# A change to a kernel

A Trainium2 kernel in Tile. Each change is traced through the code before it is run; then its result is given, and at the end why.

## The inputs

The reference program's inputs, by name, type and shape:

~~~text
x: float32 [2, 256, 64, 64]
L0_conv_w_qkv: float32 [768, 256]
L0_conv_w_proj: float32 [256, 256]
L1_conv_g_w: float32 [256, 256]
L1_conv_g_b: float32 [256]
L1_conv_theta_w: float32 [64, 64]
L1_conv_theta_b: float32 [64]
L1_conv_phi_w: float32 [64, 192]
L1_conv_phi_b: float32 [64]
L1_conv_W_w: float32 [256, 256]
L1_conv_W_b: float32 [256]
L1_conv_bn_gamma: float32 [256]
L1_conv_bn_beta: float32 [256]
L1_conv_bn_mean: float32 [256]
L1_conv_bn_var: float32 [256]
~~~

## The kernel

This version passes the check below.

~~~python
import math
from contextlib import ExitStack
import concourse.bass as bass
import concourse.tile as tile
from concourse import mybir
from concourse._compat import with_exitstack
from concourse.masks import make_identity
F32 = mybir.dt.float32
BF16 = mybir.dt.bfloat16
AF = mybir.ActivationFunctionType
ALU = mybir.AluOpType
AX = mybir.AxisListType
B, C, HH, WW = 2, 256, 64, 64
N = HH * WW
HEADS, D = 8, 32
QH = 4
QUADS = HEADS // QH
CM = C // 4
M = N // 4
P = 128
NC = C // P
NB = 512
NI = N // NB
NJ = N // P
EPS = 1e-5
G_B, W_B, GAMMA, BETA, MEAN, VAR, THETA_B, PHI_B = 0, 2, 4, 6, 8, 10, 12, 13
NPAR = 14
@with_exitstack
def conv_attention(
    ctx: ExitStack,
    tc: tile.TileContext,
    x: bass.AP,
    wqk: bass.AP,
    wv: bass.AP,
    wproj: bass.AP,
    gw: bass.AP,
    ww: bass.AP,
    thetaw: bass.AP,
    phiw: bass.AP,
    params: bass.AP,
    out: bass.AP,
):
    nc = tc.nc
    scale = 1.0 / math.sqrt(D)
    ONES, TWOS = 6, 5
    const = ctx.enter_context(tc.tile_pool(name="const", bufs=1))
    big = ctx.enter_context(tc.tile_pool(name="big", bufs=1))
    xs = ctx.enter_context(tc.tile_pool(name="xs", bufs=1))
    qkv = ctx.enter_context(tc.tile_pool(name="qkv", bufs=2))
    work = ctx.enter_context(tc.tile_pool(name="work", bufs=2))
    probs = ctx.enter_context(tc.tile_pool(name="probs", bufs=1))
    ps_s = ctx.enter_context(tc.tile_pool(name="ps_s", bufs=2, space=bass.MemoryType.PSUM))
    spare = ctx.enter_context(
        tc.tile_pool(name="spare", bufs=2, space=bass.MemoryType.DRAM)
    )
    ps_m = ctx.enter_context(tc.tile_pool(name="ps_m", bufs=4, space=bass.MemoryType.PSUM))
    def scores(name):
        return ps_s.tile([P, 2, NB], F32, tag="s", name=name)
    def scratch(name):
        return ps_m.tile([P, NB], F32, tag="m", name=name)
    def single(name):
        return probs.tile([P, 2, NB], F32, tag="one", name=name, bufs=ONES)
    def double(name):
        return probs.tile([P, 2, 2, NB], F32, tag="two", name=name, bufs=TWOS)
    wqk_sb = const.tile([P, NC, QUADS, 2, P], F32, name="wqk_sb")
    wv_sb = const.tile([P, NC, C], F32, name="wv_sb")
    par = const.tile([P, NPAR], F32, name="par")
    def load_x(b, i, t):
        nc.sync.dma_start(
            out=t, in_=x[b].rearrange("(o p) n -> p o n", p=P)[:, :, bass.ts(i, NB)]
        )
        return t
    nc.scalar.dma_start(out=wqk_sb, in_=wqk.rearrange("(o p) a t m -> p o a t m", p=P))
    nc.scalar.dma_start(out=wv_sb, in_=wv.rearrange("(o p) m -> p o m", p=P))
    nc.scalar.dma_start(out=par, in_=params)
    def late_weights(b):
        t = xs.tile([P, NC, NB], F32, tag="x", name=f"weights_{b}")
        project_w = t[:, 0, :].rearrange("p (c m) -> p c m", c=NC)
        phi_w = t[:, 1, :C].rearrange("p (c m) -> p c m", c=NC)
        theta_w = t[:CM, 1, C : C + 2 * CM]
        nc.sync.dma_start(out=project_w, in_=wproj.rearrange("(o p) m -> p o m", p=P))
        nc.sync.dma_start(out=theta_w, in_=thetaw)
        nc.sync.dma_start(out=phi_w[CM:P, 0, :], in_=phiw[0 : P - CM, :])
        nc.sync.dma_start(out=phi_w[:, 1, :], in_=phiw[P - CM :, :])
        return project_w, theta_w, phi_w
    ident = work.tile([P, P], F32, tag="r", name="ident", bufs=1)
    make_identity(nc, ident)
    ident_b = const.tile([P, P], BF16, name="ident_b")
    nc.vector.tensor_copy(ident_b, ident)
    ones = const.tile([P, P], F32, name="ones")
    nc.gpsimd.memset(ones, 1.0)
    ones_b = const.tile([P, P], BF16, name="ones_b")
    nc.vector.tensor_copy(ones_b, ones)
    bn_scale = const.tile([P, NC], F32, name="bn_scale")
    bn_shift = const.tile([P, NC], F32, name="bn_shift")
    nc.vector.tensor_scalar_add(bn_scale, par[:, VAR : VAR + NC], EPS)
    nc.scalar.activation(bn_scale, bn_scale, AF.Sqrt)
    nc.scalar.activation(bn_shift, bn_scale, AF.Exp)
    nc.vector.reciprocal(bn_scale, bn_scale)
    nc.vector.tensor_mul(bn_scale, bn_scale, par[:, GAMMA : GAMMA + NC])
    nc.vector.tensor_sub(bn_shift, par[:, W_B : W_B + NC], par[:, MEAN : MEAN + NC])
    nc.vector.tensor_mul(bn_shift, bn_shift, bn_scale)
    nc.vector.tensor_add(bn_shift, bn_shift, par[:, BETA : BETA + NC])
    t = const.tile([P, NB // P, QH, D], BF16, name="terms")
    nc.gpsimd.memset(t, 0.0)
    def negate(name, neg):
        rest = work.tile([P, NB // P, QH], F32, tag="rest", name=f"rest_{name}")
        nc.gpsimd.tensor_copy(t[:, :, :, 0], neg)
        nc.gpsimd.tensor_sub(rest, neg, t[:, :, :, 0])
        nc.gpsimd.tensor_copy(t[:, :, :, 1], rest)
        nc.gpsimd.tensor_sub(rest, rest, t[:, :, :, 1])
        nc.gpsimd.tensor_copy(t[:, :, :, 2], rest)
        def rows():
            pt = scratch(f"pt_{name}")
            for j in range(NB // P):
                nc.tensor.matmul(
                    pt[:, bass.ts(j, P)],
                    t[:, j].rearrange("p h d -> p (h d)"),
                    ident_b,
                    start=True,
                    stop=True,
                )
            to = work.tile([P, NB], BF16, tag="rows", name=f"rows_{name}")
            nc.scalar.copy(to, pt)
            return to
        return rows
    QUAD = [(b, qd) for b in range(B) for qd in range(QUADS)]
    q, k, v, kd = {}, {}, {}, {}
    held = {}
    def make(what, n, i):
        b, qd = QUAD[n]
        if (b, i) not in held:
            name = f"x_{what}_{n}_{i}"
            held.clear()
            held[b, i] = load_x(b, i, xs.tile([P, NC, NB], F32, tag="x", name=name))
        xc = held[b, i]
        name = f"{what}_{b}_{qd}_{i}"
        pq = scratch(name)
        if what == "v":
            if i == 0:
                v[n] = qkv.tile([P, NJ, QH, D], F32, tag="v", name=f"v_{n}")
            for j in range(NB // P):
                for c in range(NC):
                    nc.tensor.matmul(
                        pq[:, bass.ts(j, P)],
                        xc[:, c, bass.ts(j, P)],
                        wv_sb[:, c, bass.ts(qd, P)],
                        start=(c == 0),
                        stop=(c == NC - 1),
                    )
                if j % 2 == 1:
                    yield
            nc.scalar.copy(v[n][:, bass.ts(i, NB // P)].rearrange("p j h d -> p (j h d)"), pq)
            return
        for c in range(NC):
            nc.tensor.matmul(
                pq,
                wqk_sb[:, c, qd, 0 if what == "q" else 1, :],
                xc[:, c, :],
                start=(c == 0),
                stop=(c == NC - 1),
            )
            yield
        if what == "q":
            to = q[n, i] = qkv.tile([P, NB], F32, tag="q", name=f"q_{n}_{i}", bufs=3)
        else:
            if i == 0:
                k[n] = qkv.tile([P, N], F32, tag="k", name=f"k_{n}")
            to = k[n][:, bass.ts(i, NB)]
        nc.scalar.copy(to, pq)
        if what == "k" and i % 2 == 0 and i > 0 and n == 0:
            between(n, i // 2 - 1)
        if what == "k" and i == NI - 1 and n == 0:
            rounds(n)
        if what == "k" and i % 2 == 1 and n == 0:
            if i == 1:
                kd[n] = qkv.tile([P, NI // 4, NB], F32, tag="kd", name=f"kd_{n}")
            differences(n, i // 2, (kd[n] if i < NI // 2 else last_kd)[:, i // 2 % (NI // 4), :])
        elif what == "k" and i == NI // 2 - 1:
            kd[n] = qkv.tile([P, NI // 4, NB], F32, tag="kd", name=f"kd_{n}")
            for c in range(2):
                differences(n, c, kd[n][:, c, :])
    last_kd = const.tile([P, NI // 4, NB], F32, name="last_kd")
    def differences(n, c, to):
        two = k[n][:, bass.ts(c, 2 * NB)]
        nc.gpsimd.tensor_sub(to, two[:, NB:], two[:, :NB])
    mid_kd = const.tile([P, NI // 2 - 1, NB], F32, name="mid_kd")
    turn_kd = const.tile([P, NB // P - 1, P], F32, name="turn_kd")
    def between(n, c):
        two = k[n][:, NB * (2 * c + 1) : NB * (2 * c + 3)]
        nc.gpsimd.tensor_sub(mid_kd[:, c, :], two[:, NB:], two[:, :NB])
    def rounds(n):
        nc.gpsimd.tensor_sub(
            turn_kd,
            k[n][:, P:NB].rearrange("p (a n) -> p a n", n=P),
            k[n][:, N - NB : N - P].rearrange("p (a n) -> p a n", n=P),
        )
    def renew(i, j, n):
        if (i, j) == (NI - 1, NJ - 6):
            between(n + 1, 0)
        elif (i, j) == (NI - 1, NJ - 4):
            between(n + 1, 1)
        elif (i, j) == (NI - 1, NJ - 2):
            differences(n + 1, 2, last_kd[:, 0, :])
            between(n + 1, 2)
        elif (i, j) == (0, 0):
            differences(n, 3, last_kd[:, 1, :])
        elif (i, j) == (0, 2):
            rounds(n)
    def during(n, i):
        if i < NI - 2:
            return [("q", n, i + 2), ("k", n + 1, i), ("v", n + 1, i)]
        if i == NI - 2:
            return [("k", n + 1, i), ("k", n + 1, i + 1), ("q", n + 1, 0)]
        return [("v", n + 1, i - 1), ("v", n + 1, i), ("q", n + 1, 1)]
    reduced, cut = None, None
    LEAST = -3.4028234663852886e38
    part = const.tile([P, NB // P, QH, NI], F32, name="part")
    nc.vector.memset(part, LEAST)
    def product(n, i, g, h, keys, ps=None):
        if ps is None:
            ps = scratch(f"ps_{n}_{i}_{g}_{h}")
        nc.tensor.matmul(
            ps,
            q[n, i][bass.ts(h, D), bass.ts(g, P)],
            keys[bass.ts(h, D), :],
            start=True,
            stop=True,
        )
        return ps
    def plain(n, i, g, h, j):
        nonlocal reduced
        ps = product(n, i, g, h, k[n][:, bass.ts(j, NB)])
        reduced = nc.vector.tensor_reduce(part[:, g, h, j : j + 1], ps, AX.X, ALU.max)
    def pair(n, i, g, h, jp):
        nonlocal cut
        ps = product(n, i, g, h, (kd[n] if jp < NI // 4 else last_kd)[:, jp % (NI // 4), :])
        over = work.tile([P, NB], F32, tag="over", name=f"over_{n}_{i}_{g}_{h}")
        cut = nc.scalar.activation(over, ps, AF.Relu)
        yield
        joint(product(n, i, g, h, k[n][:, bass.ts(2 * jp, NB)]), over, g, h, jp)
        yield
    def joint(ps, over, g, h, jp):
        nonlocal reduced
        reduced = nc.vector.tensor_tensor_reduce(
            out=ps,
            in0=ps,
            in1=over,
            scale=1.0,
            scalar=LEAST,
            op0=ALU.add,
            op1=ALU.max,
            accum_out=part[:, g, h, 2 * jp : 2 * jp + 1],
        )
    def first_block():
        order = [(jp, g) for jp in range(NI // 2) for g in range(NB // P)]
        over = {}
        for slot in range(2 * len(order) + 1):
            todo = []
            for two, at in ((0, slot), (2, slot - 1)):
                if not 0 <= at < 2 * len(order):
                    continue
                jp, g = order[at // 2]
                if two == 0 and at % 2 == 0:
                    t = double(f"over_{jp}_{g}")
                    over[at // 2] = t.rearrange("p a b n -> p (a b) n")
                s = scores(f"ps_{jp}_{g}_{at % 2}") if two else None
                if at % 2 == 0:
                    keys = (kd[0] if jp < NI // 4 else last_kd)[:, jp % (NI // 4), :]
                else:
                    keys = k[0][:, bass.ts(2 * jp, NB)]
                for h in (two, two + 1):
                    ps = product(0, 0, g, h, keys, s[:, h - 2, :] if two else None)
                    todo.append((ps, over[at // 2][:, h, :], g, h, jp, at % 2))
            for ps, o, g, h, jp, second in todo:
                if second:
                    joint(ps, o, g, h, jp)
                else:
                    nc.scalar.activation(o, ps, AF.Relu)
            yield
    G = NB // P
    def of_head(n, i, h):
        chunks = 0 if h < 2 else NI // 2 if i == 0 and n > 0 else NI
        pairs = [(g, jp) for jp in range(chunks // 2) for g in range(G)]
        plains = [(g, j) for g in range(G) for j in range(chunks, NI)]
        if h == 3:
            if not plains:
                g, jp = pairs.pop()
                plains = [(g, 2 * jp), (g, 2 * jp + 1)]
            plain(n, i, plains[0][0], h, plains[0][1])
            plains = plains[1:]
            yield
        for x in pairs:
            yield from pair(n, i, x[0], h, x[1])
        for x in plains:
            plain(n, i, x[0], h, x[1])
            yield
    def maxima(n, i):
        if (n, i) == (0, 0):
            yield from first_block()
        else:
            heads = [of_head(n, i, h) for h in range(QH)]
            for step in range(G * NI):
                for two in (0, 1), ((2, 3) if step % 2 == 0 else (3, 2)):
                    for h in two:
                        next(heads[h])
                    yield
        neg = work.tile([P, NB // P, QH], F32, tag="neg", name=f"neg_{n}_{i}")
        nc.vector.tensor_reduce(neg, part, AX.X, ALU.max, negate=True)
        rows.append(negate(f"{n}_{i}", neg))
        if i == 0 and n > 0:
            nc.vector.memset(part[:, :, 2:, :], LEAST)
    rows = []
    def all_maxima():
        for n in range(len(QUAD)):
            for i in range(NI):
                yield from maxima(n, i)
    maxes = all_maxima()
    def advance(steps, n=1):
        for _ in range(n):
            next(steps, None)
    seen = set()
    def make_rows():
        for i, r in enumerate(rows):
            if callable(r):
                if i in seen:
                    rows[i] = r()
                seen.add(i)
    def attend(b, y):
        class Block:
            def __init__(self, qd, i):
                self.n, self.qd, self.i = QUAD.index((b, qd)), qd, i
                self.name = f"{b}_{qd}_{i}"
                self.rows = self.n * NI + i
                self.num = y[:, qd, bass.ts(i, NB)]
                self.sums = {}
                self.last = []
        def keys(j):
            return j % NI * (NB // P) + j // NI
        def score(s, pair, blk, j):
            c, a = j % NI, j // NI
            if j == 0:
                kj = k[blk.n][:, :P]
            elif c == 0:
                kj = turn_kd[:, a - 1, :]
            else:
                made = mid_kd if c % 2 == 0 else kd[blk.n] if c < NI // 2 else last_kd
                at = c // 2 - 1 if c % 2 == 0 else c // 2 % 2
                kj = made[:, at, bass.ts(a, P)]
            for t in range(2):
                h = 2 * pair + t
                nc.tensor.matmul(
                    s[:, t, :],
                    kj[bass.ts(h, D), :],
                    q[blk.n, blk.i][bass.ts(h, D), :],
                    start=False,
                    stop=True,
                    skip_group_check=j > 0,
                )
        def subtract(s, pair, blk):
            for t in range(2):
                h = 2 * pair + t
                nc.tensor.matmul(
                    s[:, t, :],
                    ones_b[bass.ts(h, D), :],
                    rows[blk.rows][bass.ts(h, D), :],
                    start=True,
                    stop=False,
                )
        def weigh(blk, j, p):
            w = scratch(f"w_{blk.name}_{j}")
            for h in range(QH):
                nc.tensor.matmul(
                    w[bass.ts(h, D), :],
                    v[blk.n][:, keys(j), h, :],
                    p[h // 2][:, h % 2, :],
                    start=True,
                    stop=True,
                )
            if j == 0:
                nc.vector.tensor_copy(blk.num, w)
            else:
                nc.vector.tensor_add(blk.num, blk.num, w)
        added = None
        def add(blk, j, p, two):
            nonlocal added
            if j == 0:
                blk.sums[0] = p[0]
            elif j % 2 and (blk.n, blk.i) == (len(QUAD) - 1, NI - 1):
                if j == 1:
                    blk.last.append(p[0])
                else:
                    nc.vector.tensor_add(blk.last[0], blk.last[0], p[0])
            elif j < NJ - 1:
                added = nc.gpsimd.tensor_add(blk.sums[0], blk.sums[0], p[0])
            if j % 2:
                n = 1 + j // 2 % 2
                if j < 4:
                    blk.sums[n] = two
                else:
                    sent = nc.gpsimd.dma_start(out=blk.sums[n], in_=two, accum_op=ALU.add)
            if j == NJ - 1 and (blk.n, blk.i) != (len(QUAD) - 1, NI - 1):
                with tc.issue_after(sent.ins):
                    added = nc.gpsimd.tensor_add(blk.sums[0], blk.sums[0], p[0])
        def normalize(blk):
            theirs = [blk.sums[n][:, j] for j in range(2) for n in (1, 2)]
            if (blk.qd, blk.i) != (QUADS - 1, NI - 1):
                with tc.issue_after(added.ins):
                    nc.gpsimd.dma_start(out=blk.sums[1], in_=blk.sums[2], accum_op=ALU.add)
                yield
                theirs = [single(f"whole_{blk.name}")]
                with tc.issue_after(added.ins):
                    nc.gpsimd.tensor_add(theirs[0], blk.sums[1][:, 0], blk.sums[1][:, 1])
                yield
            den = scratch(f"den_{blk.name}")
            mine = [[blk.sums[0], *blk.last], theirs]
            for n in range(max(map(len, mine))):
                for h in range(QH):
                    those = mine[h // 2]
                    if n < len(those):
                        nc.tensor.matmul(
                            den[bass.ts(h, D), :],
                            ones[:, :D],
                            those[n][:, h % 2, :],
                            start=(n == 0),
                            stop=(n == len(those) - 1),
                        )
            r = work.tile([P, NB], F32, tag="r", name=f"r_{blk.name}", bufs=1)
            nc.scalar.copy(r, den)
            yield
            if (blk.qd, blk.i) == (QUADS - 1, NI - 1):
                nc.vector.reciprocal(r, r)
            else:
                flat = [spare.tile([QH, NB], F32, tag=f"flat{a}", name=f"flat{a}_{blk.name}") for a in range(2)]
                few = work.tile([P, NB // D], F32, tag="few", name=f"few_{blk.name}")
                nc.sync.dma_start(out=flat[0], in_=r[::D, :])
                nc.sync.dma_start(out=few, in_=flat[0].rearrange("h (c e) -> (h c) e", c=D))
                for _ in range(5):
                    yield
                with tc.issue_after(reduced.ins):
                    nc.vector.reciprocal(few, few)
                nc.sync.dma_start(out=flat[1].rearrange("h (c e) -> (h c) e", c=D), in_=few)
                for h in range(QH):
                    nc.sync.dma_start(
                        out=r[bass.ts(h, D), :], in_=flat[1][h : h + 1, :].broadcast_to([D, NB])
                    )
                for _ in range(13):
                    yield
            with tc.issue_after(added.ins):
                nc.gpsimd.tensor_mul(blk.num, blk.num, r)
        waiting, normal = None, iter(())
        for qd in range(QUADS):
            for i in range(NI):
                blk = Block(qd, i)
                items = [x for x in during(blk.n, i) if x[1] < len(QUAD)]
                both = [None, None]
                for j in range(NJ):
                    if j % 2 == 0:
                        two = double(f"p_{blk.name}_{j}_1")
                    p = [single(f"p_{blk.name}_{j}_0"), two[:, j % 2]]
                    for pair in (1, 0):
                        if j == 0:
                            s = both[pair] = scores(f"s_{blk.name}_{j}_{pair}")
                            subtract(s, pair, blk)
                            advance(maxes)
                            score(s, pair, blk, j)
                        else:
                            s = both[pair]
                            score(s, pair, blk, j)
                            advance(maxes)
                        with ExitStack() as order:
                            if cut is not None:
                                order.enter_context(tc.issue_after(cut.ins))
                            nc.scalar.activation(p[pair], s, AF.Exp, scale=scale)
                    if waiting is not None:
                        weigh(*waiting)
                        if j == 0:
                            normal = normalize(waiting[0])
                    add(blk, j, p, two)
                    waiting = blk, j, p
                    if j in (1, 5) or j >= AFTER:
                        advance(normal)
                    if j % 2 == 0:
                        make_rows()
                        if i > 0 and blk.n + 1 < len(QUAD) or i == 0 and blk.n > 0:
                            with tc.issue_after(added.ins) if added else ExitStack():
                                renew(i, j, blk.n)
                    elif j % 8 == 3 and j > 8 and items:
                        advance(make(*items.pop(0)), 9)
        weigh(*waiting)
        return normalize(blk)
    def project(b, y, normal, wproj_sb):
        for i in range(NI):
            if i == NI // 2:
                for _ in normal:
                    pass
            cols = bass.ts(i, NB)
            xc = load_x(b, i, single(f"x_res_{b}_{i}"))
            s = scores(f"proj_{b}_{i}")
            for o in range(NC):
                for c in range(NC):
                    nc.tensor.matmul(
                        s[:, o, :],
                        wproj_sb[:, c, bass.ts(o, P)],
                        y[:, c, cols],
                        start=(c == 0),
                        stop=(c == NC - 1),
                    )
            nc.vector.tensor_add(y[:, :, cols], s, xc)
    def pooled(ap):
        return ap.rearrange("p (r a w b) -> p r w a b", a=2, w=WW // 2, b=2)
    def non_local(b, y, theta_w, phi_w):
        theta = [double(f"theta_{b}_{t}") for t in range(2)]
        sums = double(f"sums1_{b}")
        theta = [t[:, a, c, :] for t in theta for a in range(2) for c in range(2)]
        kv = qkv.tile([P, M + NC * M + M - 2 * P], F32, tag="k", name=f"kv_{b}")
        phi = kv[:, :M]
        dphi = kv[:, (1 + NC) * M :]
        wg = kv[:, M : (1 + NC) * M].rearrange("p (m o) -> p m o", o=C)
        gs = qkv.tile([P, NC * (M + 2 * C)], F32, tag="v", name=f"g_{b}")
        g, gw_sb, ww_sb = (
            gs[:, NC * a : NC * z].rearrange("p (c m) -> p c m", c=NC)
            for a, z in ((0, M), (M, M + C), (M + C, M + 2 * C))
        )
        nc.sync.dma_start(out=gw_sb, in_=gw.rearrange("(o p) m -> p o m", p=P))
        nc.sync.dma_start(out=ww_sb, in_=ww.rearrange("(o p) m -> p o m", p=P))
        for i in range(NI):
            cols, small = bass.ts(i, NB), bass.ts(i, NB // 4)
            s = scores(f"tp_{b}_{i}")
            with ExitStack() as order:
                if i:
                    order.enter_context(tc.issue_after(last_g.ins))
                nc.tensor.matmul(s[:, 0, :], theta_w, y[:CM, 0, cols], start=True, stop=True)
            nc.tensor.matmul(
                s[:, 1, :], phi_w[CM:, 0, :], y[CM:, 0, cols], start=True, stop=False
            )
            nc.tensor.matmul(s[:, 1, :], phi_w[:, 1, :], y[:, 1, cols], start=False, stop=True)
            nc.scalar.activation(
                theta[i], s[:, 0, :], AF.Identity, bias=par[:, THETA_B : THETA_B + 1]
            )
            nc.vector.tensor_reduce(
                phi[:, small].rearrange("p (r w) -> p r w", w=WW // 2),
                pooled(s[:, 1, :]),
                AX.XY,
                ALU.max,
            )
            nc.vector.tensor_scalar_add(
                phi[:, small], phi[:, small], par[:, PHI_B : PHI_B + 1]
            )
            s = scores(f"g_{b}_{i}")
            for o in range(NC):
                for c in range(NC):
                    last_g = nc.tensor.matmul(
                        s[:, o, :],
                        gw_sb[:, c, bass.ts(o, P)],
                        y[:, c, cols],
                        start=(c == 0),
                        stop=(c == NC - 1),
                    )
                nc.vector.tensor_reduce(
                    g[:, o, small].rearrange("p (r w) -> p r w", w=WW // 2),
                    pooled(s[:, o, :]),
                    AX.XY,
                    ALU.max,
                )
                nc.vector.tensor_scalar_add(
                    g[:, o, small], g[:, o, small], par[:, G_B + o : G_B + o + 1]
                )
        nc.gpsimd.tensor_sub(dphi, phi[:, 2 * P :], phi[:, : M - 2 * P])
        for t in range(M // P // 2):
            a = scratch(f"wg_{b}_{t}")
            for j in range(2):
                for c in range(NC):
                    nc.tensor.matmul(
                        a[:, bass.ts(j, C)],
                        g[:, c, bass.ts(2 * t + j, P)],
                        ww_sb[:, c, :],
                        start=(c == 0),
                        stop=(c == NC - 1),
                    )
            nc.scalar.copy(
                wg[:, bass.ts(t, 2), :].rearrange("p m o -> p (m o)"), a
            )
        ready = []
        def maxima1():
            for i in range(NI):
                neg = work.tile([P, NB // P, QH], F32, tag="neg1", name=f"neg1_{b}_{i}")
                nc.gpsimd.memset(neg, 0.0)
                for g in range(NB // P):
                    f = scores(f"f_{b}_{i}_{g}")
                    for h in range(2):
                        half = bass.ts(h, CM)
                        nc.tensor.matmul(
                            f[:, h, :],
                            theta[i][half, bass.ts(g, P)],
                            phi[half, bass.ts(h, NB)],
                            start=True,
                            stop=True,
                        )
                    nc.vector.tensor_reduce(neg[:, g, 0:1], f, AX.XY, ALU.max, negate=True)
                    if g < NB // P - 1:
                        yield
                nc.vector.tensor_copy(neg[:, :, 2], neg[:, :, 0])
                ready.append(negate(f"l1_{b}_{i}", neg))
                yield
        maxes1 = maxima1()
        dst = out[b].rearrange("(o p) n -> p o n", p=P)
        last = M // P // 2 - 1
        acc, waiting = {}, None
        def weigh(i, t, p):
            if t == 0:
                acc[i] = [scratch(f"y_{b}_{i}_0"), scratch(f"y_{b}_{i}_1")]
                acc[i].append(sums[:, i // 2 % 2, i % 2, :])
                nc.gpsimd.tensor_add(acc[i][NC], p[:, 0, :], p[:, 1, :])
            else:
                for j in range(2):
                    nc.gpsimd.tensor_add(acc[i][NC], acc[i][NC], p[:, j, :])
            for j in range(2):
                edge = dict(start=(t == 0 and j == 0), stop=(t == last and j == 1))
                for o in range(NC):
                    nc.tensor.matmul(
                        acc[i][o], wg[:, 2 * t + j, bass.ts(o, P)], p[:, j, :], **edge
                    )
            if t == last:
                finish.append(i)
        finish = []
        def result(i):
            cols = bass.ts(i, NB)
            z = single(f"z_{b}_{i}")
            den = scratch(f"den1_{b}_{i}")
            nc.tensor.matmul(den, ones, acc[i][NC], start=True, stop=True)
            r = work.tile([P, NB], F32, tag="r", name=f"r1_{b}_{i}", bufs=1)
            nc.vector.reciprocal(r, den)
            for o in range(NC):
                nc.vector.scalar_tensor_tensor(
                    z[:, o, :], acc[i][o], bn_scale[:, o : o + 1], r, ALU.mult, ALU.mult
                )
                nc.vector.scalar_tensor_tensor(
                    z[:, o, :], z[:, o, :], bn_shift[:, o : o + 1], y[:, o, cols], ALU.add, ALU.add
                )
            nc.sync.dma_start(out=dst[:, :, cols], in_=z)
        advance(maxes1, NB // P + 2)
        later = ready[0]()
        for i in range(NI):
            rows = later
            for t in range(last + 1):
                if t == 0:
                    s = scores(f"f2_{b}_{i}")
                for h in range(2):
                    half = bass.ts(h, CM)
                    keys = phi if t == 0 else dphi[:, 2 * P * (t - 1) :]
                    nc.tensor.matmul(
                        s[:, h, :],
                        keys[half, bass.ts(h, P)],
                        theta[i][half, :],
                        start=(t == 0),
                        stop=(t > 0),
                        skip_group_check=t > 0,
                    )
                for h in range(2):
                    half = bass.ts(h, CM)
                    if t == 0:
                        nc.tensor.matmul(
                            s[:, h, :], ones_b[half, :], rows[half, :], start=False, stop=True
                        )
                p = single(f"p1_{b}_{i}_{t}")
                nc.scalar.activation(p, s, AF.Exp)
                if waiting is not None:
                    weigh(*waiting)
                waiting = (i, t, p)
                if finish:
                    result(finish.pop())
                if t == last and i + 1 < NI:
                    later = ready[i + 1]()
                advance(maxes1)
        weigh(*waiting)
        result(finish.pop())
    LEAD = 4
    AFTER = 8
    x0 = big.tile([P, NC, N], F32, tag="y", name="x0")
    for i in range(NI):
        held[0, i] = load_x(0, i, x0[:, :, bass.ts(i, NB)])
    for what, i in (("k", 0), ("k", 1), ("q", 0)):
        advance(make(what, 0, i), 3)
    for what, i in [("k", i) for i in range(2, NI)] + [("v", 0), ("v", 1)]:
        advance(make(what, 0, i), 3)
        advance(maxes, G)
    advance(maxes)
    advance(make("q", 0, 1), 3)
    for i in range(2, NI):
        advance(maxes)
        advance(make("v", 0, i), 3)
        if i in (3, 5):
            make_rows()
    advance(maxes, 2 * LEAD - NI + 2)
    held.clear()
    for b in range(B):
        y = big.tile([P, NC, N], F32, tag="y", name=f"y{b}")
        normal = attend(b, y)
        project_w, *conv_w = late_weights(b)
        project(b, y, normal, project_w)
        non_local(b, y, *conv_w)
_OUT = (B, C, HH, WW)
def _layouts(i):
    import numpy as np
    def t(w):
        return np.ascontiguousarray(np.asarray(w).T)
    def channels(v):
        v = np.asarray(v)
        if v.shape[0] < P:
            v = np.tile(v, P // v.shape[0])
        return v.reshape(-1, P).T
    wt = t(i["L0_conv_w_qkv"])
    q, k = (wt[:, s * C : (s + 1) * C].reshape(C, QUADS, P) for s in range(2))
    names = ["g_b", "W_b", "bn_gamma", "bn_beta", "bn_mean", "bn_var", "theta_b", "phi_b"]
    return {
        "x": np.ascontiguousarray(i["x"]).reshape(B, C, N),
        "wqk": np.ascontiguousarray(np.stack([q, k], axis=2)),
        "wv": np.ascontiguousarray(wt[:, 2 * C :]),
        "wproj": t(i["L0_conv_w_proj"]),
        "gw": t(i["L1_conv_g_w"]),
        "ww": t(i["L1_conv_W_w"]),
        "thetaw": np.tile(t(i["L1_conv_theta_w"]), (1, 2)),
        "phiw": np.tile(t(i["L1_conv_phi_w"]), (1, 2)),
        "params": np.ascontiguousarray(
            np.concatenate([channels(i["L1_conv_" + n]) for n in names], axis=1)
        ),
    }
def kernel(**inputs):
    import concourse.bacc as bacc
    from concourse.bass_utils import run_bass_kernel_spmd
    nc = bacc.Bacc("TRN2", target_bir_lowering=False, num_devices=1)
    arrays, args = {}, []
    for name, a in _layouts(inputs).items():
        arrays[f"in_{name}_dram"] = a
        args.append(
            nc.dram_tensor(
                f"in_{name}_dram", a.shape, mybir.dt.from_np(a.dtype), kind="ExternalInput"
            ).ap()
        )
    args.append(nc.dram_tensor("out_0_dram", (B, C, N), F32, kind="ExternalOutput").ap())
    with tile.TileContext(nc) as tc:
        conv_attention(tc, *args)
    r = run_bass_kernel_spmd(nc, [arrays], core_ids=[0])
    return r.results[0]["out_0_dram"].reshape(_OUT)
~~~

## The check

Each version is built for the chip and then run in the instruction-level simulator with its race detector on. The run must end, and the outputs must be finite and agree with the reference within bounds. A version can fail by a data race, a semaphore race, a deadlock, NaN or inf, wrong values, a read of memory that it has not written, or a refusal by the build. The simulator fills memory that was never written with NaN and refuses most reads of bytes that still belong to an earlier tile. Tile gives a tile its slot at its first write; tiles of one tag take their slots in the order in which the code first writes them, while other ready work may be reordered; a deadlock over slots is found when the kernel is built.

## Change 1, to the kernel above

~~~diff
--- before.py
+++ after.py
@@ -120,7 +120,7 @@
                     start=True,
                     stop=True,
                 )
-            to = work.tile([P, NB], BF16, tag="rows", name=f"rows_{name}")
+            to = work.tile([P, NB], BF16, tag="rows", name=f"rows_{name}", bufs=1)
             nc.scalar.copy(to, pt)
             return to
         return rows
@@ -207,12 +207,22 @@
             differences(n, 3, last_kd[:, 1, :])
         elif (i, j) == (0, 2):
             rounds(n)
+    first_kd = {}
     def during(n, i):
         if i < NI - 2:
-            return [("q", n, i + 2), ("k", n + 1, i), ("v", n + 1, i)]
+            return {11: [("q", n, i + 2)], NJ - 2: [("k", n + 1, i), ("v", n + 1, i)]}
         if i == NI - 2:
-            return [("k", n + 1, i), ("k", n + 1, i + 1), ("q", n + 1, 0)]
-        return [("v", n + 1, i - 1), ("v", n + 1, i), ("q", n + 1, 1)]
+            return {
+                11: [("k", n + 1, i), ("v", n + 1, i)],
+                19: [("q", n + 1, 0)],
+                NJ - 2: [("k", n + 1, i + 1), ("v", n + 1, i + 1)],
+            }
+        return {7: [("q", n + 1, 1)]}
+    def before_all(n):
+        held.clear()
+        first_kd[n] = xs.tile([P, NI // 4, NB], F32, tag="x", name=f"first_kd_{n}")
+        for c in range(2):
+            differences(n, NI // 4 + c, first_kd[n][:, c, :])
     reduced, cut = None, None
     LEAST = -3.4028234663852886e38
     part = const.tile([P, NB // P, QH, NI], F32, name="part")
@@ -234,7 +244,8 @@
         reduced = nc.vector.tensor_reduce(part[:, g, h, j : j + 1], ps, AX.X, ALU.max)
     def pair(n, i, g, h, jp):
         nonlocal cut
-        ps = product(n, i, g, h, (kd[n] if jp < NI // 4 else last_kd)[:, jp % (NI // 4), :])
+        those = kd[n] if jp < NI // 4 else first_kd[n] if i == 0 and n > 0 else last_kd
+        ps = product(n, i, g, h, those[:, jp % (NI // 4), :])
         over = work.tile([P, NB], F32, tag="over", name=f"over_{n}_{i}_{g}_{h}")
         cut = nc.scalar.activation(over, ps, AF.Relu)
         yield
@@ -280,7 +291,7 @@
             yield
     G = NB // P
     def of_head(n, i, h):
-        chunks = 0 if h < 2 else NI // 2 if i == 0 and n > 0 else NI
+        chunks = 0 if h < 2 else NI
         pairs = [(g, jp) for jp in range(chunks // 2) for g in range(G)]
         plains = [(g, j) for g in range(G) for j in range(chunks, NI)]
         if h == 3:
@@ -308,8 +319,6 @@
         neg = work.tile([P, NB // P, QH], F32, tag="neg", name=f"neg_{n}_{i}")
         nc.vector.tensor_reduce(neg, part, AX.X, ALU.max, negate=True)
         rows.append(negate(f"{n}_{i}", neg))
-        if i == 0 and n > 0:
-            nc.vector.memset(part[:, :, 2:, :], LEAST)
     rows = []
     def all_maxima():
         for n in range(len(QUAD)):
@@ -335,6 +344,7 @@
                 self.num = y[:, qd, bass.ts(i, NB)]
                 self.sums = {}
                 self.last = []
+                self.apart = None
         def keys(j):
             return j % NI * (NB // P) + j // NI
         def score(s, pair, blk, j):
@@ -379,6 +389,9 @@
                 )
             if j == 0:
                 nc.vector.tensor_copy(blk.num, w)
+            elif j == NJ - LEAD - 2 and (blk.n, blk.i) != (len(QUAD) - 1, NI - 1):
+                blk.apart = work.tile([P, NB], F32, tag="apart", name=f"w_{blk.name}", bufs=1)
+                nc.scalar.copy(blk.apart, w)
             else:
                 nc.vector.tensor_add(blk.num, blk.num, w)
         added = None
@@ -444,7 +457,13 @@
                     nc.sync.dma_start(
                         out=r[bass.ts(h, D), :], in_=flat[1][h : h + 1, :].broadcast_to([D, NB])
                     )
-                for _ in range(13):
+                for _ in range(4):
+                    yield
+            if blk.apart is not None:
+                with tc.issue_after(added.ins):
+                    nc.gpsimd.tensor_add(blk.num, blk.num, blk.apart)
+            if (blk.qd, blk.i) != (QUADS - 1, NI - 1):
+                for _ in range(8):
                     yield
             with tc.issue_after(added.ins):
                 nc.gpsimd.tensor_mul(blk.num, blk.num, r)
@@ -452,7 +471,7 @@
         for qd in range(QUADS):
             for i in range(NI):
                 blk = Block(qd, i)
-                items = [x for x in during(blk.n, i) if x[1] < len(QUAD)]
+                items = during(blk.n, i)
                 both = [None, None]
                 for j in range(NJ):
                     if j % 2 == 0:
@@ -485,8 +504,12 @@
                         if i > 0 and blk.n + 1 < len(QUAD) or i == 0 and blk.n > 0:
                             with tc.issue_after(added.ins) if added else ExitStack():
                                 renew(i, j, blk.n)
-                    elif j % 8 == 3 and j > 8 and items:
-                        advance(make(*items.pop(0)), 9)
+                        if (i, j) == (NI - 1, 8) and blk.n + 1 < len(QUAD):
+                            with tc.issue_after(added.ins):
+                                before_all(blk.n + 1)
+                    for item in items.get(j, ()):
+                        if item[1] < len(QUAD):
+                            advance(make(*item), 9)
         weigh(*waiting)
         return normalize(blk)
     def project(b, y, normal, wproj_sb):
~~~

### Trace

1. The hunks, in order.
 - `rows` tag in `work`: `bufs=1` instead of the pool's 2, a `[P, NB]` BF16 tile.
 - `during` returns a dict of trip `j` to items. The new `before_all` clears `held` and writes `first_kd[n]`, a tile on tag `x` in `xs` (bufs=1).
 - `pair` picks `first_kd` for `i == 0 and n > 0`, `jp >= 2`.
 - `of_head`: heads 2 and 3 always take 8 chunks.
 - `maxima`: the memset of `part` goes.
 - `weigh`: at j = 26, a scalar copy of PSUM `w` into `apart` (tag `apart`, bufs=1). `normalize` adds it to `blk.num` on gpsimd.
 - The attend loop takes items by `j` and calls `before_all` at (7, 8).

2. Pace of `maxes`. The first block yields 2*16+1 = 33 times. Before attend the advances are 8*4 + 1 + 6 + 2 = 41, so 8 belong to maxima(0,1). Each later maxima yields 32*2 = 64 times, and a block advances 64 times. Hence in block (n,i) the next maxima ends at j = 28, and the one after it starts there, one step per trip.

3. Are k, q and kd ready for maxima(n+1,0), which starts at block (n,6), j = 28? `q(n+1,0)` comes at j = 19 and k 6 at j = 11. Head 3 pops pair (3,3), so its first plain reads chunk 6, already made. k 7 comes at j = 30; heads 0 and 1 first need it at step 7, block 7 j = 3. `kd[n+1]` is made with k 3, in block 3. All precede their readers.

4. Does `first_kd` exist in time? jp = 2 begins at step 16 for head 2, block 7 j = 12; the write is at j = 8, from k chunks 4 to 7. `differences(n, 2 + c, first_kd[:, c])` matches `jp % 2`. The last read is at about j = 27. The tag's former tile is the x chunk of `q(n+1,1)`, finished at j = 7. The next tile is `late_weights`, or the load for `q(n+1,2)` at j = 11 of the next block. `held` is empty, so no stale chunk is picked up. Closed.

5. Does `part` keep stale odd columns without the memset? Heads 2 and 3 write odd columns only at (g 3, h 3, column 7), which every later maxima rewrites through the popped pair's plains. In the first block that column holds the initial LEAST. Head 3 counts 1 + 30 + 1 = 32 steps. Closed.

6. `apart`: ScalarE reads PSUM and writes SBUF; gpsimd then reads only SBUF, so the operands are legal (the Trainium skill's PSUM page bars GpSimd from PSUM alone). The write is at the weigh for j = 26. The read is in the next block: advances at 1, 5, 8, then five and four more yields put it near j = 17, before the next write. For (1,7) `project` drains the generator. Closed.

7. Space, in bytes per partition. const is about 20608 with small tiles rounded to 32. big 32768, xs 4096, qkv 32768 + 32768 + 6144 + 8192 = 79872. work: r 2048, rows 1024, over 4096, apart 2048, small tiles 512, together 9728. probs 24576 + 40960 = 65536. The sum is 212608. The Trainium skill's SBUF page gives about 208 KiB usable, about 212,800. It fits by about 200 bytes.

8. Is one `rows` slot enough inside attend? `rows(n,i+1)` is appended at j = 28, marked seen there and made at j = 30. `rows(n,i)` is last read by `subtract` at j = 0. The slot is free within attend.

9. Does a `rows` tile live across the phase between attends? `all_maxima` runs over all four quads. In block (1,7), the last of attend(0), maxima(2,0) ends at j = 28. `make_rows` at j = 30 then calls `rows[16]()`, whose `nc.scalar.copy(to, pt)` takes the sole slot. The only reader is `subtract` for n = 2, i = 0, in attend(1), after project(0) and non_local(0).

10. What does non_local(0) ask of that tag? `later = ready[0]()` comes from `negate`, so it also makes a tile with `tag="rows"` in `work`. Its first write must wait until `rows_2_0` is released, that is, until `subtract` of block (2,0) has run.

11. Can that `subtract` run early by reordering? It writes a `scores` tile on tag `s`, and tiles of that tag are first written in code order. All `f2_0_i` tiles come before it, with two slots. `f2_0_0` is closed by `ones_b[half, :], rows[half, :]`, which needs the l1 rows tile that has no slot. So f2 tiles fill tag `s`, later f2 tiles cannot start, and the scores of (2,0) never get a slot. The cycle is: l1 rows wait for `subtract(2,0)`, which waits for tag `s`, which waits for l1 rows. With two `rows` slots the second one served non_local; now it is gone.

12. Within non_local itself one slot would do: the rows of i are read at t = 0 and the next are made at t = 3. The fault is only the tile carried over from attend(0).

13. Weighing: steps 3 to 8 close. Steps 9 to 11 give a circular wait over slots on every schedule, met when the kernel is built, before any value is computed. The forecast is a deadlock over the `rows` tag.

Verdict before the run: it deadlocks (chance of passing: 4 in 100).

### Result

The version deadlocked.

~~~text
DeadlockException: Deadlock detected!
Tile x_k_3_0_17879 (needed by I-17880, InstDMACopy from kernel.py::69) is waiting for a slot of tag 'x' of pool 'xs' (bufs=1); all of that tag's slots are held by x_q_2_2_17325.
Tile rows_l1_0_0_16341 (needed by I-16342, InstTensorCopy from kernel.py::124) is waiting for a slot of tag 'rows' of pool 'work' (bufs=1); all of that tag's slots are held by rows_2_0_16018.
Tile neg1_0_4_16558 (needed by I-16559, InstMemset from kernel.py::611) is waiting for a slot of tag 'neg1' of pool 'work' (bufs=2); all of that tag's slots are held by neg1_0_2_16386, neg1_0_3_16472.
Tile f_0_2_2_16436 (needed by I-16437, InstMatmult from kernel.py::616) is waiting for a slot of tag 's' of pool 'ps_s' (bufs=2); all of that tag's slots are held by f2_0_0_16343, f2_0_1_16413.
If the tiles on a line above must be live at the same time, raise bufs= for their tag or give some of them another tag.
  line 765, in kernel: with tile.TileContext(nc) as tc:
~~~

## Trying a fix

Steps 9 to 11 found this: rows_2_0 holds the one rows slot that rows_l1_0_0 needs, while f2_0_0 and f2_0_1 hold tag s. Two slots would total 213632 bytes against about 212,800, so let the non_local rows take the then idle apart slot.

~~~diff
--- before.py
+++ after.py
@@ -104,5 +104,5 @@
     t = const.tile([P, NB // P, QH, D], BF16, name="terms")
     nc.gpsimd.memset(t, 0.0)
-    def negate(name, neg):
+    def negate(name, neg, tag="rows"):
         rest = work.tile([P, NB // P, QH], F32, tag="rest", name=f"rest_{name}")
         nc.gpsimd.tensor_copy(t[:, :, :, 0], neg)
@@ -121,5 +121,5 @@
                     stop=True,
                 )
-            to = work.tile([P, NB], BF16, tag="rows", name=f"rows_{name}", bufs=1)
+            to = work.tile([P, NB], BF16, tag=tag, name=f"rows_{name}", bufs=1)
             nc.scalar.copy(to, pt)
             return to
@@ -625,5 +625,5 @@
                         yield
                 nc.vector.tensor_copy(neg[:, :, 2], neg[:, :, 0])
-                ready.append(negate(f"l1_{b}_{i}", neg))
+                ready.append(negate(f"l1_{b}_{i}", neg, "apart"))
                 yield
         maxes1 = maxima1()
~~~

The last apart tile of each attend is read before non_local begins. Each l1 rows tile is read at t = 0, before its successor at t = 3, so one slot serves. The tile takes 1024 of the slot's 2048 bytes, leaving the total at 212608. The x, neg1 and s lines should clear as consequences. The remaining risk is a second fault in the new schedule that the deadlock hid; the recounted slot orders make that unlikely. Chance of passing: 86 in 100.

The patched version passed the check.

The pass confirms that the layer-1 rows can live in the `apart` slot and shows no second fault under the check; it was not run on a chip. The patch cures the fault and keeps the change whole. It gives up some freedom between phases: the first `apart` copy of `attend(1)` now also waits for the last layer-1 rows to be read. The `over` tag, with two slots of 2048 bytes, looks like another place to mend.

## Why change 1 failed

Two stated rules decide the case: a slot is freed only after the last use of its tile, and tiles of one tag are first written in code order. With one `rows` slot, the reader that would free it stands behind writers that need it. Before the change, the default `bufs=2` of the `work` pool left `non_local` a second slot beside the tile carried over from `attend(0)`.

On a chip. The build stops while the instructions are being ordered, so no program exists and nothing reaches a chip.

The trace in hindsight. The forecast was right, and steps 9 to 11 decided it. Step 6 is one trip early in "put it near j = 17": advances at 1, 5, 8, 9 to 13 and 14 to 17 spend all the yields, so the `apart` add comes at j = 18, still before the write at j = 27, when the j = 26 weigh is issued. Step 11 looks only to "later f2 tiles", while the tile the message shows waiting for `s` is `f_0_2_2`, from `maxima1`. Step 4's last read of `first_kd`, head 2's last pair at step 30, starts at j = 26, one trip before its "about j = 27". The other counts in steps 2 to 5 and the 212608 bytes of step 7 recount correctly. No second fault was named, and the pass of the patched version agrees with the closings of steps 3 to 7.

To carry over. When a tag's `bufs` is cut, check whether tiles made in one phase are read only after a later phase that takes the same tag, and whether the slots they leave are enough for that phase. Then follow the other tags, here `s`, whose code order keeps that reader from running early.
